# A change to a kernel

A Trainium2 kernel in Tile. Each change is traced through the code before it is run; then its result is given, and at the end why.

## The inputs

From the reference program:

~~~python
kernel_name = 'mk_gnn_preln_d1_gnn_r8_c1a144'
def setup_inputs(seed: int=0):
    np.random.seed(seed)
    _w = jnp.asarray
    def _rec_inputs():
        import jax
        import jax.numpy as jnp
        _gk = jax.random.key(seed)
        x = -0.0005121 + 1.001 * jax.random.normal(jax.random.fold_in(_gk, 1), (12500, 64), jnp.float32)
        _s = jax.random.randint(jax.random.fold_in(_gk, 2), (200000,), 0, 12500, jnp.int32)
        _d = jax.random.randint(jax.random.fold_in(_gk, 3), (200000,), 0, 12500, jnp.int32)
        _loop = jnp.arange(12500, dtype=jnp.int32)
        src = jnp.concatenate([_s, _d, _loop])
        dst = jnp.concatenate([_d, _s, _loop])
        _o = jnp.argsort(dst, stable=True)
        src = src[_o]
        dst = dst[_o]
        edge_attr_32 = -9.77346e-05 + 0.999888 * jax.random.normal(jax.random.fold_in(_gk, 12), (412500, 32), jnp.float32)
        return (x, src, dst, edge_attr_32)
    x, src, dst, edge_attr_32 = _rec_inputs()
    def _L0_gnn_setup():
        import jax, jax.numpy as jnp
        import numpy as np
        N_NODES = 6250
        N_EDGES = 200000
        NODE_DIM = 64
        EDGE_DIM = 32
        UNITS = 64
        def _glorot(key, shape):
            fan_in, fan_out = (shape[0], shape[1])
            lim = jnp.sqrt(6.0 / (fan_in + fan_out))
            return jax.random.uniform(key, shape, jnp.float32, -lim, lim)
        key = jax.random.key(seed)
        ks = jax.random.split(key, 16)
        msg_in = 2 * NODE_DIM + EDGE_DIM
        upd_in = NODE_DIM + UNITS
        return {'node_features': jax.random.normal(ks[0], (N_NODES, NODE_DIM), jnp.float32), 'edge_features': jax.random.normal(ks[1], (N_EDGES, EDGE_DIM), jnp.float32), 'senders': jax.random.randint(ks[2], (N_EDGES,), 0, N_NODES, jnp.int32), 'receivers': jnp.sort(jax.random.randint(ks[3], (N_EDGES,), 0, N_NODES, jnp.int32)), 'W1': _glorot(ks[4], (msg_in, UNITS)), 'b1': jnp.zeros((UNITS,), jnp.float32), 'W2': _glorot(ks[5], (UNITS, UNITS)), 'b2': jnp.zeros((UNITS,), jnp.float32), 'Wa1': _glorot(ks[6], (msg_in, UNITS)), 'ba1': jnp.zeros((UNITS,), jnp.float32), 'Wa2': _glorot(ks[7], (UNITS, 1)), 'ba2': jnp.zeros((1,), jnp.float32), 'Wu1': _glorot(ks[8], (upd_in, UNITS)), 'bu1': jnp.zeros((UNITS,), jnp.float32), 'Wu2': _glorot(ks[9], (UNITS, UNITS)), 'bu2': jnp.zeros((UNITS,), jnp.float32)}
    _L0_gnn_all = _L0_gnn_setup()
    _L0_gnn_in = {k: v for k, v in _L0_gnn_all.items() if k in ('W1', 'b1', 'W2', 'b2', 'Wa1', 'ba1', 'Wa2', 'ba2', 'Wu1', 'bu1', 'Wu2', 'bu2')}
    del _L0_gnn_all
    return {'x': x, 'src': src, 'dst': dst, 'edge_attr_32': edge_attr_32, 'L0_gnn_W1': _L0_gnn_in['W1'], 'L0_gnn_b1': _L0_gnn_in['b1'], 'L0_gnn_W2': _L0_gnn_in['W2'], 'L0_gnn_b2': _L0_gnn_in['b2'], 'L0_gnn_Wa1': _L0_gnn_in['Wa1'], 'L0_gnn_ba1': _L0_gnn_in['ba1'], 'L0_gnn_Wa2': _L0_gnn_in['Wa2'], 'L0_gnn_ba2': _L0_gnn_in['ba2'], 'L0_gnn_Wu1': _L0_gnn_in['Wu1'], 'L0_gnn_bu1': _L0_gnn_in['bu1'], 'L0_gnn_Wu2': _L0_gnn_in['Wu2'], 'L0_gnn_bu2': _L0_gnn_in['bu2']}
~~~

## The kernel

This version passes the check below. Parts that the changes do not touch are left out, as marked.

~~~python
from contextlib import ExitStack
import concourse.bass as bass
import concourse.tile as tile
from concourse import bass_isa, mybir
from concourse._compat import with_exitstack
from concourse.masks import make_identity
F32 = mybir.dt.float32
I32 = mybir.dt.int32
AF = mybir.ActivationFunctionType
ALU = mybir.AluOpType
AX = mybir.AxisListType
ENG = mybir.EngineType
PSUM = bass.MemoryType.PSUM
DRAM = bass.MemoryType.DRAM
P = 128
EP = 128
D = 64
DE = 32
U = 64
C = 2 * U
S1 = U + 1
K = 8
G = 16
R = 32
SHIFT = 8
W = R + SHIFT
WR = 64
H = K // 2
E2 = H * EP
B = 4
# ... lines 31 to 41 stand in the diff
BIG = 3.0e38
UNSET = 1.0e30
PARTS = [("pair", 4 * C), ("we", C), ("bias", C), ("wu2h", 2 * D), ("wa2", U), ("bu2", D), ("w2b", U), ("wu1a", U), ("wu2", D), ("ba2", 1), ("w_bup", 2 * U), ("bu1", 1)]
# ... lines 45 to 51 stand in the diff
    T = src.shape[1]
    NG = T // K
    NP = NB * P
    CB = 14 if NB % 14 == 0 else 2
    full = n_edges // EP
    const = ctx.enter_context(tc.tile_pool(name="const", bufs=1))
# ... lines 58 to 64 stand in the diff
    xb_d = dram.tile([NT, P, NC * D], F32, name="xb_d")
    ident = const.tile([P, P], F32, name="ident")
    make_identity(nc, ident)
    w_all = const.tile([P, sum(n for _, n in PARTS)], F32, name="w_all")
    part, at = {}, 0
    for name, n in PARTS:
        part[name] = w_all[:, at:at + n]
        at += n
    nh = sum(n for _, n in PARTS[:HALVED])
    w_pair = part["pair"].rearrange("p (r n) -> p r n", r=2)
# ... lines 75 to 79 left out
    src_full = const.tile([P, T], I32, name="src_sb")
    src_sb = src_full[:EP]
    base_sb = const.tile([1, NG + 1], I32, name="base_sb")
    iota_w = const.tile([P, 2, W], F32, name="iota_w")
    nc.gpsimd.iota(iota_w, pattern=[[-SHIFT, 2], [1, W]], base=0, channel_multiplier=0,
# ... lines 85 to 91 left out
    nc.gpsimd.affine_select(real, real, pattern=[[-EP, K]], compare_op=ALU.is_ge, fill=0.0,
                            base=n_edges - 1 - (NG - 1) * K * EP, channel_multiplier=-1)
    unreal = const.tile([EP, K], F32, name="unreal")
    nc.vector.tensor_scalar(unreal, real, 1.0, BIG, op0=ALU.subtract, op1=ALU.mult)
    zero = const.tile([P, P], F32, name="zero")
    nc.vector.memset(zero, 0.0)
    dloc = const.tile([EP, T], F32, name="dloc")
    bj = const.tile([P, NG, 2], F32, name="bj")
    hS = const.tile([2 * D, NP + 2 * W], F32, name="hS")
# ... lines 101 to 107 stand in the diff
        x_v = x.rearrange("(p b) d -> p b d", b=NB)
        sizes = [8] + [min(CB, NB - 16 - c) for c in range(0, NB - 16, CB)] + [8] if NB > 16 else [NB]
        chunks = [(sum(sizes[:i]), n) for i, n in enumerate(sizes)]
        xcs = []
        room = hS.shape[1] - NP // 2
        for i, (c, n) in enumerate(chunks):
            at = NP // 2 + i * CB * D
            if (i + 1) * CB * D <= room:
                xc = hS[:, at:at + n * D].rearrange("p (b d) -> p b d", d=D)
            else:
                xc = node.tile([P, CB, D], F32, name="xc", bufs=1)[:, :n, :]
# ... lines 119 to 123 left out
        nc.sync.dma_start(src_full, src)
        nc.sync.dma_start(base_sb[:, :NG], first)
        dst_full = node1.tile([P, T], I32, name="dst_sb")
        nc.sync.dma_start(dst_full, dst)
        dst_sb = dst_full[:EP]
        base_full = node1.tile([P, NG], I32, name="base_p")
        base_p = base_full[:EP]
        nc.sync.dma_start(base_full, bass.AP(tensor=first.tensor, offset=first.offset,
                                             ap=[[0, P], [1, NG]]))
        pin = tc.keep_in_program_order
        def windows():
            pin(nc.vector.tensor_tensor(dloc.rearrange("p (g k) -> p g k", k=K),
                                        dst_sb.rearrange("p (g k) -> p g k", k=K),
                                        base_p[:, :, None].to_broadcast([EP, NG, K]), ALU.subtract))
            last4 = dloc.rearrange("p (g k) -> p g k", k=K)[:, :, H:]
            pin(nc.vector.tensor_scalar(last4, last4, -float(SHIFT), None, op0=ALU.add))
            pin(nc.vector.tensor_tensor(dloc[:, T - K:], dloc[:, T - K:], real, ALU.mult))
            for h in range(2):
                pin(nc.vector.tensor_scalar(bj[:, :, h], base_full, iota_p, float(SHIFT * h),
                                            op0=ALU.add, op1=ALU.add))
            fall = node1.tile([EP, NG - 1], F32, name="fall")
            pin(nc.vector.tensor_tensor(fall, base_p[:, :NG - 1], base_p[:, 1:], ALU.subtract))
# ... lines 146 to 148 left out
        pin(nc.scalar.activation(node1.tile([P, 1], F32, name="spare"), eps, AF.Sqrt))
        xms, sqs, rstds, hs, tss = ({} for _ in range(5))
        def squares(i):
            subtract(i)
            square(i)
        def subtract(i):
            n = chunks[i][1]
            total = node.tile([P, CB], F32, name="total")[:, :n]
            pin(nc.vector.tensor_reduce(total, xcs[i], AX.X, ALU.add))
            xm = xms[i] = node.tile([P, CB, D], F32, name="xm", bufs=3)[:, :n, :]
            pin(nc.vector.scalar_tensor_tensor(xm, total[:, :, None].to_broadcast([P, n, D]), -1.0 / D,
                                               xcs[i], op0=ALU.mult, op1=ALU.add))
        def square(i):
            n = chunks[i][1]
            sq = sqs[i] = node.tile([P, CB, D], F32, name="sq", bufs=3)[:, :n, :]
            pin(nc.scalar.activation(sq, xms[i], AF.Square))
        def totals(i):
            n = chunks[i][1]
            rstd = rstds[i] = node.tile([P, CB], F32, name="rstd")[:, :n]
            pin(nc.vector.tensor_reduce(rstd, sqs.pop(i), AX.X, ALU.add))
        def deviation(i):
            pin(nc.scalar.activation(rstds[i], rstds[i], AF.Sqrt, bias=eps, scale=1.0 / D))
        def normal(i):
            n = chunks[i][1]
            rstd = rstds.pop(i)
            pin(nc.vector.reciprocal(rstd, rstd))
            h = hs[i] = node.tile([P, CB, D], F32, name="h")[:, :n, :]
            pin(nc.vector.scalar_tensor_tensor(h, xms.pop(i), 0.0,
                                               rstd[:, :, None].to_broadcast([P, n, D]),
                                               op0=ALU.max, op1=ALU.mult))
        def transpose(i):
            c, nn = chunks[i]
            h = hs.pop(i)
            pts = []
            for b in range(0, nn, 8):
# ... lines 184 to 188 left out
                pin(nc.scalar.copy(hT[:, q:q + n // 2, :], pt[:, :n // 2, :]))
        def senders(i, first, last):
            c, nn = chunks[i]
            last = min(last, nn)
            if first == 0:
                tss[i] = node.tile([P, CB, C], F32, name="ts")[:, :nn, :]
            ts = tss[i]
            for b in range(first, last, 4):
                m = min(4, last - b)
                pn = node_ps.tile([P, 4, C], F32, name="pn", bufs=4)
                for k in range(0, m, 2):
                    pin(nc.tensor.matmul(pn[:, k:k + 2, :], hT[:, (c + b + k) // 2, :],
                                         w_pair[:, 0], start=True, stop=True))
                pin(nc.scalar.copy(ts[:, b:b + m, :], pn[:, :m, :]))
            if last == nn:
                pin(nc.sync.dma_start(
                    ts_d.rearrange("(p b) f -> p b f", b=NB)[:, c:c + nn, :], tss.pop(i)))
# ... lines 206 to 209 left out
        pin(nc.vector.tensor_scalar(w_all[:, :nh], w_all[:, :nh], 0.5, None, op0=ALU.mult))
        for i in range(nch + 1):
# ... lines 212 to 219 left out
            if i + 2 < nch:
                subtract(i + 2)
# ... lines 222 to 228 left out
        for c, nn in chunks:
            tr = node.tile([P, CB, C], F32, name="tr")[:, :nn, :]
            for b in range(0, nn, 4):
                n = min(4, nn - b)
                pn = node_ps.tile([P, 4, C], F32, name="pn", bufs=4)
                for i in range(0, n, 2):
                    pin(nc.tensor.matmul(pn[:, i:i + 2, :], hT[:, (c + b + i) // 2, :],
                                         w_pair[:, 1], start=True, stop=True))
                pin(nc.vector.tensor_tensor(tr[:, b:b + n, :], pn[:, :n, :],
                                            bias[:, None, :].to_broadcast([P, n, C]), ALU.add))
            pin(nc.scalar.dma_start(
                tr_d[:NP, :].rearrange("(p b) f -> p b f", b=NB)[:, c:c + nn, :], tr))
        pin(nc.scalar.dma_start(tr_d[NP:, :], zero[:WR, :]))
    one_pass(tc, n_edges, locals())
    again = nc.values_load(wrong[0:1, 0:1], min_val=0, max_val=1,
                           skip_runtime_bounds_check_because="it is the outcome of a comparison")
    with tc.If(again > 0, label="again"):
        general(tc, n_edges, locals(), dst[:EP])
def tile_bias(tc, c, first, v, work, ps, bus):
    nc = tc.nc
    pin = tc.keep_in_program_order
    m = min(NC, v["NB"] - c)
    if first:
        bus[c] = work.tile([U, P * NC], F32, name="bu", bufs=1)[:, :P * m]
    elif m <= 4:
        return
    i = 0 if first else 4
# ... lines 256 to 258 left out
    to = bus[c].rearrange("u (h k p b) -> u k h p b", h=2, k=2, b=m // 2)
    for b in range(i, i + n):
# ... lines 261 to 265 left out
        at = b - k * (m // 2)
        pin(nc.vector.tensor_scalar(
            to[:, k, :, :, at:at + 2 * q - 1:2],
            pb[rows, (b - i) // 2:(b - i) // 2 + q, :].rearrange("u q (h p) -> u h p q", h=2),
            v["bu1"][rows], None, op0=ALU.add))
def tile_bias_out(tc, c, v, bus):
    m = min(NC, v["NB"] - c)
# ... lines 273 to 275 left out
def halves(ap, c, n, k, NB):
    return ap.rearrange("(h p b) d -> p h b d", h=2, b=NB)[:, :, c + k * n // 2:c + (k + 1) * n // 2, :]
def tile_rest(tc, c, step, v, work, rest):
    nc = tc.nc
    n = min(NC, v["NB"] - c)
    if step == 0:
        xt = rest[c] = work.tile([P, 4 * P], F32, name="xt", bufs=1)[:, :n * D]
        for k in range(2):
            nc.sync.dma_start(
                xt[k * P // 2:(k + 1) * P // 2].rearrange("p (h b d) -> p h b d", h=2, d=D),
                halves(v["x"], c, n, k, v["NB"]))
    elif step == 1:
        xv = rest[c].rearrange("p (b d) -> p b d", d=D)
        tc.keep_in_program_order(
            nc.vector.tensor_tensor(xv, xv, v["bu2_r"][:, None, :].to_broadcast([P, n, D]), ALU.add))
    else:
        nc.sync.dma_start(v["xb_d"][c // NC, :, :n * D], rest.pop(c))
def one_pass(tc, n_edges, v):
    nc = tc.nc
    NB, T, NG, NP, NT = (v[k] for k in ("NB", "T", "NG", "NP", "NT"))
    ident, iota_w, bj, dloc, src_full, base_sb, real, unreal, far, wrong = (
        v[k] for k in ("ident", "iota_w", "bj", "dloc", "src_full", "base_sb", "real", "unreal",
                       "far", "wrong"))
    ts_d, tr_d, bq_d, xb_d, edge, dst_row = (
        v[k] for k in ("ts_d", "tr_d", "bq_d", "xb_d", "edge", "dst_row"))
    wa2, ba2_c, w2b, wu1a, wu2h, we, gather = (
        v[k] for k in ("wa2", "ba2_c", "w2b", "wu1a", "wu2h", "we", "gather"))
    ACTS, WINS, AHEAD = 8, 3, 2
    starts = list(range(0, NG - 11, B)) + [NG - 11, NG - 9] + list(range(NG - 7, NG))
# ... lines 305 to 307 left out
    pin = tc.keep_in_program_order
    with ExitStack() as ctx:
        keep = ctx.enter_context(tc.tile_pool(name="keep", bufs=1))
        NH = NP // 2
        sums = keep.tile([P, NH + 2 * W], F32, name="sums")
        stand = v["hS"][D:, NH:]
        bases = keep.tile([33, NG + 1], I32, name="bases")
# ... lines 315 to 317 left out
        nc.vector.tensor_scalar(base_lo[:, :NG], base_sb[:, :NG], float(NH), float(W),
                                op0=ALU.min, op1=ALU.add)
        nc.vector.tensor_scalar(base_hi[:, :NG], base_sb[:, :NG], float(W - NH), 0.0,
                                op0=ALU.add, op1=ALU.max)
        nmax = keep.tile([P, NS + 1], F32, name="nmax")
        nc.vector.memset(nmax[:, 0:1], BIG)
        scale = keep.tile([P, NS], F32, name="scale")
        total = keep.tile([P, 1], F32, name="total")
        nc.vector.memset(total, 0.0)
        start = keep.tile([P, 2], F32, name="start")
        nc.vector.memset(start[:, 0:1], 0.0)
        nc.vector.memset(start[:, 1:2], UNSET)
        ones = keep.tile([P, P], F32, name="ones")
        nc.vector.memset(ones, 1.0)
        inv = keep.tile([P, 1], F32, name="inv")
# ... lines 333 to 339 stand in the diff
            nc.vector.memset(pick[D + R * h:D + R * h + 1, h * U:(h + 1) * U], 1.0)
        w2u = keep.tile([S1, 2, U], F32, name="w2u")
        acts = [keep.tile([EP, K, S1], F32, name=f"acts{i}") for i in range(ACTS)]
        for a in acts:
            nc.vector.memset(a[:, :, U:S1], 1.0)
        wins = [keep.tile([P, 2, 2, C], F32, name=f"wins{i}") for i in range(WINS)]
        for w in wins:
            nc.vector.memset(w, 0.0)
            for r in range(2):
                rows = slice(WR + r * DE, WR + (r + 1) * DE)
                nc.vector.tensor_copy(w[rows, :, r, :], we[rows, None, :].to_broadcast([DE, 2, C]))
        with tc.tile_pool(name="work2", bufs=2) as work2, \
# ... lines 352 to 358 stand in the diff
            nc.vector.tensor_copy(w2t, w2t_ps)
            w2u_ps = one_ps.tile([P, 4, P], F32, name="mt")[:S1, 0, :U]
# ... lines 361 to 409 stand in the diff
            def registers(g, engine, at, base=base_sb, top=NP - 1):
                n = min(NQ, NG + (base is not base_sb) - g)
                _, regs = nc.values_load_multi_w_load_instructions(
                    base[0:1, g:g + n], engines=[engine], min_val=0, max_val=top,
                    skip_runtime_bounds_check_because=WHY)
                for i in range(n):
                    at[g + i] = regs[i]
            def load(g):
                t = g * K
                if g % NQ == 0:
# ... lines 420 to 426 stand in the diff
                        in_offset=bass.IndirectOffsetOnAxis(ap=src_full[:rows, t + j:t + j + 1], axis=0))
                if g % NQ == 0:
                    n = min(NQ, NG - g) * E2
                    eo = eos[g // NQ % 2]
                    i = g // NQ % 2
                    db = dbs[i * WR:(i + 1) * WR].bitcast(I32)
                    for i in range(g, min(g + NQ, NG)):
                        e = slice((i - g) * E2, (i - g + 1) * E2)
                        ees[i] = eo[:, e], db[:, e]
                    nc.sync.dma_start(eo[WR:, :n],
                                      edge[:, g * E2:g * E2 + n])
                    for r in range(2):
                        nc.sync.dma_start(
                            db[r * R:(r + 1) * R, :n],
                            bass.AP(tensor=dst_row.tensor, offset=dst_row[r:r + 1, g * E2:].offset,
                                    ap=[[0, R], [1, n]]))
                eo, db = ees.pop(g)
                win = wins[g % WINS]
                for r in range(2):
                    nc.sync.dma_start(win[r * R:(r + 1) * R, :, r, :],
                                      tr_w[bass.ds(at_sp[g], R), :, :])
                for h in range(2):
                    e = slice(h * E2 // 2, (h + 1) * E2 // 2)
                    pin(nc.vector.tensor_scalar(eo[:WR, e], db[:, e], bj[g // NQ % 2 * WR:(g // NQ % 2 + 1) * WR, g, h:h + 1], None,
                                                op0=ALU.is_equal))
# ... lines 452 to 472 stand in the diff
                if g < NG - 1:
                    message()
                att = th[:, :, 0:U]
                pin(nc.vector.scalar_tensor_tensor(att, th[:, :, 0:U], 1.0, gs[:, :, 0:U],
                                                   op0=ALU.add, op1=ALU.mult))
                pin(nc.vector.tensor_tensor(att, att, wa2[:EP, None, :].to_broadcast([EP, K, U]),
                                            ALU.mult))
                k = (g - starts[s]) * K
                pin(nc.vector.tensor_reduce(lgs[s][:, k:k + K], att, AX.X, ALU.add))
                if then:
                    then()
                if g == starts[s] + size[s] - 1:
                    mts[s] = top(s)
                if g == NG - 1:
                    message()
            def top(s):
                n = size[s] * K
                lg = lgs[s]
                pin(nc.vector.tensor_tensor(lg[:, :n], lg[:, :n], ba2_c[:EP].to_broadcast([EP, n]), ALU.add))
                if s == NS - 1:
                    pin(nc.vector.tensor_tensor(lg[:, n - K:n], lg[:, n - K:n], real, ALU.mult))
                    pin(nc.vector.tensor_tensor(lg[:, n - K:n], lg[:, n - K:n], unreal, ALU.add))
                mx = small.tile([EP, 1], F32, name="mx")
                pin(nc.vector.tensor_reduce(mx, lg[:, :n], AX.X, ALU.max))
                mt = one_ps.tile([P, 4, P], F32, name="mt")[:, 0, :EP]
                pin(nc.tensor.transpose(mt, mx.to_broadcast([EP, P]), ident[:EP, :EP]))
                return mt
            def weigh(s):
                n = size[s] * K
                gm = small.tile([P, 1], F32, name="gm")
                pin(nc.vector.tensor_reduce(gm, mts.pop(s), AX.X, ALU.max, negate=True))
                pin(nc.vector.tensor_tensor(nmax[:, s + 1:s + 2], gm, nmax[:, s:s + 1], ALU.min))
                fall = small.tile([P, 1], F32, name="fall")
                pin(nc.vector.tensor_tensor(fall, nmax[:, s + 1:s + 2], nmax[:, s:s + 1], ALU.subtract))
                pin(nc.scalar.activation(scale[:, s:s + 1], fall, AF.Exp))
                p = ps_[s] = small.tile([EP, B * K], F32, name="p")
                psum = small.tile([EP, 1], F32, name="psum")
                pin(nc.scalar.activation(p[:, :n], lgs.pop(s)[:, :n], AF.Exp, bias=nmax[:EP, s + 1:s + 2],
                                         accum_out=psum))
                psums[s] = psum
            def by_node(g):
# ... lines 514 to 524 stand in the diff
                                         start=j == 0, stop=j == K - 1))
# ... lines 526 to 532 stand in the diff
                                     start=True, stop=True))
            def put(g, part=None):
                if g % NQ == 0 and g not in at_lo:
                    registers(g, ENG.DVE, at_lo, base_lo, NH + W)
                    registers(g, ENG.DVE, at_hi, base_hi, NH + W)
                s = batch[g]
                for h, at in enumerate((at_lo, at_hi)):
                    rows, cells = slice(h * U, (h + 1) * U), bass.ds(at[g], W)
                    if part != "stand":
                        pp = pps[g]
                        if g == starts[s]:
                            pin(nc.vector.scalar_tensor_tensor(sums[rows, cells], sums[rows, cells],
                                                               scale[rows, s:s + 1], pp[rows],
                                                               op0=ALU.mult, op1=ALU.add))
                        else:
                            pin(nc.vector.tensor_tensor(sums[rows, cells], sums[rows, cells], pp[rows],
                                                        ALU.add))
                    if part != "sums":
                        pin(nc.vector.tensor_copy(stand[h * R:(h + 1) * R, cells],
                                                  nmax[h * R:(h + 1) * R, s + 1:s + 2].to_broadcast([R, W])))
            assert NB % 2 == 0 and NT <= 13
            bs, xs, spare = {}, {}, {}
            def width(t):
                return min(NC, NB - t * NC)
            def inputs(t):
                n = P // 2 * NC
                if t < 8:
                    i = (t // 4 + (NG - 1) // NQ + 1) % 2
                    bs[t], xs[t] = eos[i][:, t % 4 * n:(t % 4 + 1) * n], hS[:, t * n:(t + 1) * n]
                else:
                    gs = gather.tile([P, K, C], F32, name="gs").rearrange("p k c -> p (k c)")
                    bs[t], xs[t] = gs[:, :n], gs[:, n:]
# ... lines 565 to 573 left out
            def totals(s):
                pin(nc.vector.scalar_tensor_tensor(total[:EP], total[:EP], scale[:EP, s:s + 1], psums.pop(s),
                                                   op0=ALU.mult, op1=ALU.add))
            def sum_up(g):
# ... lines 578 to 582 left out
                    put(two)
                yield
                if one is not None:
                    project(one)
                if g is not None:
                    s = batch[g]
                    weigh_upto(s)
                    if g == starts[s]:
                        totals(s)
# ... lines 592 to 598 stand in the diff
            for g in range(NG):
                more = None
                if done <= g - B - 1 or g >= NG - 14 and done < g - 3 or g >= NG - 8 and done < g - 2 or \
                        g >= NG - 6 and done < g - 1 or g >= NG - 4 and done < g:
                    more, done = sum_up(done), done + 1
                if more and g == NG - 1:
                    next(more)
                begin(g)
                if more and g < NG - 1:
                    next(more)
                if g < 4:
                    w = -(-(NH + 2 * W) // 4)
                    for k, table in enumerate((sums, stand)):
                        piece = table[:, g * w:min((g + 1) * w, NH + 2 * W)]
# ... lines 613 to 625 stand in the diff
                    next(more)
# ... lines 627 to 633 stand in the diff
                    for _ in sum_up(done):
                        pass
                    done += 1
                    if g == starts[batch[g]] + size[batch[g]] - 1:
                        weigh_upto(batch[g])
                for t in {NG - 5: [0, 1], NG - 4: [2, 3], NG - 2: range(4, NT)}.get(g, []):
                    inputs(t)
                if g == min(30, NG):
                    pin(nc.vector.tensor_reduce(far[:, 0:1], dloc, AX.X, ALU.max))
                    pin(nc.vector.tensor_scalar(far[:, 0:1], far[:, 0:1], -float(R - 1), None,
                                                op0=ALU.add))
                if g == min(40, NG):
                    pin(nc.vector.tensor_reduce(far[:, 1:2], dloc, AX.X, ALU.min, negate=True))
                if g == min(46, NG):
                    worst = small.tile([EP, 1], F32, name="worst", bufs=1)
                    pin(nc.vector.tensor_reduce(worst, far, AX.X, ALU.max))
                    worst_ps = one_ps.tile([P, 4, P], F32, name="mt")[:EP, 0, :EP]
                    pin(nc.tensor.transpose(worst_ps, worst.to_broadcast([EP, EP]), ident[:EP, :EP]))
# ... lines 652 to 654 left out
                if g >= 16 and g // 8 - 2 < NT:
# ... lines 656 to 658 left out
                    elif g % 8 in (0, 3, 6):
                        tile_rest(tc, c, g % 8 // 3, v, work2, rest)
            tc.mark_branch_hint_location("again", "LikelyTaken",
                                         engines=[ENG.SP, ENG.DVE, ENG.PE, ENG.Activation])
            two, one = at[1], at[0]
            end(NG - 1, then=lambda: put(two))
            out_of(one)
            weigh_upto(NS - 1)
            totals(NS - 1)
            project(one)
            by_node(NG - 1)
            put(one, "stand")
# ... lines 671 to 677 stand in the diff
            acts_ps = [free_ps[0]]
            sv, fv = (t[:, W:W + NH].rearrange("f (p b) -> f p b", b=NB) for t in (sums, stand))
            facs, ths, pos = {}, {}, {}
            def factor(t):
                n = width(t)
                if t in (1, 2):
                    acts_ps.append(one_ps.tile([P, 4, P], F32, name=(None, "sp", "mt")[t]).rearrange("p k c -> p (k c)"))
                fac = facs[t] = acts_ps[t % 3][:, :P // 2 * n]
                pin(nc.tensor.matmul(fac.rearrange("u (p b) -> u p b", b=n), pick[D:],
                                     fv[:, :, t * NC:t * NC + n], start=True, stop=True))
                pin(nc.scalar.activation(fac, fac, AF.Exp, bias=last, scale=-1.0))
            def first(t):
                n = width(t)
                fac, ut = facs.pop(t), uts[t % 3][:, :P // 2 * n]
                for k in range(2):
                    pin(nc.vector.scalar_tensor_tensor(
# ... lines 694 to 696 left out
                        op0=ALU.mult, op1=ALU.mult))
                pin(nc.gpsimd.tensor_tensor(ut, ut, bs.pop(t), ALU.add))
            def silu(t):
                n = P // 2 * width(t)
                ut, th = uts[t % 3][:, :n], acts_ps[t % 3][:, :n]
                pin(nc.scalar.activation(th, ut, AF.Tanh, scale=0.5))
                pin(nc.vector.scalar_tensor_tensor(ut, th, 1.0, ut, op0=ALU.add, op1=ALU.mult))
            def second(t):
                n = width(t) // 2
                uv = uts[t % 3][:, :P * n].rearrange("u (m i) -> u i m", i=n)
                po = pos[t] = free_ps[1 + t % 2][:, :H * 2 * D].rearrange("p (i h d) -> p i h d", h=2, d=D)[:, :n]
                for i in range(n):
                    pin(nc.tensor.matmul(po[:, i, :, :], uv[:, i], wu2h, start=True, stop=True))
            def rest(t):
                n = width(t)
                res = outs[t % 3][:, :n * D]
                rv, xv = (a.rearrange("p (h i d) -> p i h d", h=2, d=D) for a in (res, xs.pop(t)))
                pin(nc.vector.tensor_tensor(rv, pos.pop(t), xv, ALU.add))
                for k in range(2):
                    nc.sync.dma_start(
                        halves(v["out"], t * NC, n, k, NB),
# ... lines 718 to 725 left out
            for t in range(NT + 2):
                if t < NT:
                    first(t)
# ... lines 729 to 737 left out
def general(tc, n_edges, v, dst):
    nc = tc.nc
    NB, T, NG, NP, CB, full = (v[k] for k in ("NB", "T", "NG", "NP", "CB", "full"))
    ident, src_sb, ts_d, tr_d, edge, dram = (
        v[k] for k in ("ident", "src_sb", "ts_d", "tr_d", "edge", "dram"))
    wa2, ba2_c, bu2_r, w2b, wu1a, wu2, bu_d, w_edge = (
        v[k] for k in ("wa2", "ba2_c", "bu2_r", "w2b", "wu1a", "wu2", "bu_d", "we"))
    with ExitStack() as ctx:
        keep = ctx.enter_context(tc.tile_pool(name="keep_g", bufs=1))
        act_d = dram.tile([EP, T, S1], F32, name="act_d")
        sum_d = [dram.tile([NP + P, S1], F32, name=f"sum_d{r}") for r in range(TABLES)]
        before = keep.tile([EP, EP], F32, name="before")
        nc.vector.memset(before, 1.0)
        nc.gpsimd.affine_select(before, before, pattern=[[-1, EP]], compare_op=ALU.is_gt, fill=0.0,
                                base=0, channel_multiplier=1)
        spare = keep.tile([EP, 1], F32, name="spare")
        nc.gpsimd.iota(spare, pattern=[[0, 1]], base=NP, channel_multiplier=1,
                       allow_small_or_imprecise_dtypes=True)
        dst_sb = v["hS"][:EP, :T].bitcast(I32)
        nc.sync.dma_start(dst_sb, dst)
# ... lines 758 to 762 left out
        rows = (NP + P) // P
# ... lines 764 to 768 left out
        with tc.tile_pool(name="bu_g", bufs=2) as work:
            for t in range(v["NT"]):
                m = min(NC, NB - t * NC)
# ... lines 772 to 775 left out
                for h in range(2):
                    for k in range(2):
                        nc.scalar.copy(
# ... lines 779 to 782 left out
        with tc.tile_pool(name="gather_g", bufs=2) as gather, \
                tc.tile_pool(name="edge_g", bufs=2) as work, \
                tc.tile_pool(name="edge_g_ps", bufs=2, space=PSUM) as edge_ps:
            for g in range(0, T, G):
                ng = min(G, T - g)
                et = work.tile([DE, 2, G // 2 * EP], F32, name="et")
                for r in range(2):
                    nc.sync.dma_start(et[:, r, :ng // 2 * EP],
                                      edge[r * DE:(r + 1) * DE, g // 2 * EP:(g + ng) // 2 * EP])
                act = work.tile([EP, G, S1], F32, name="act")
                nc.vector.memset(act[:, :, U:S1], 1.0)
                for k in range(0, ng, K):
                    gs = gather.tile([EP, K, C], F32, name="gs_g")
                    gd = gather.tile([EP, K, C], F32, name="gd_g")
                    for j in range(K):
                        t = g + k + j
                        for to, table, idx in ((gs, ts_d, src_sb), (gd, tr_d, dst_sb)):
                            nc.gpsimd.indirect_dma_start(
                                out=to[:, j, :], out_offset=None, in_=table[:, :],
                                in_offset=bass.IndirectOffsetOnAxis(ap=idx[:, t:t + 1], axis=0))
                    pe = edge_ps.tile([P, K, C], F32, name="pe_g")[:EP]
# ... lines 804 to 807 left out
                    nc.vector.tensor_tensor(gs, gs, gd, ALU.add)
                    nc.vector.tensor_tensor(gs, pe, gs, ALU.add)
                    nc.scalar.activation(act[:, k:k + K, 0:U], gs[:, :, U:C], AF.Silu, scale=2.0)
                    att = work.tile([EP, K, U], F32, name="att_g")
                    nc.scalar.activation(att, gs[:, :, 0:U], AF.Silu, scale=2.0)
                    nc.vector.tensor_tensor(att, att, wa2[:EP, None, :].to_broadcast([EP, K, U]), ALU.mult)
                    nc.vector.tensor_reduce(logit[:, g + k:g + k + K], att, AX.X, ALU.add)
                nc.sync.dma_start(act_d[:, g:g + ng, :], act[:, :ng, :])
        nc.vector.tensor_scalar(logit, logit, ba2_c[:EP], None, op0=ALU.add)
        if full < T:
            nc.gpsimd.affine_select(logit[:, full:], logit[:, full:], pattern=[[-EP, T - full]],
                                    compare_op=ALU.is_ge, fill=NEG, base=n_edges - 1 - full * EP,
# ... lines 820 to 825 left out
        nc.vector.tensor_scalar(top_all, top_all, -1.0, None, op0=ALU.mult)
# ... lines 827 to 829 left out
        nc.vector.tensor_reduce(total[:EP], logit, AX.X, ALU.add)
        inv = keep.tile([P, 1], F32, name="inv_g")
        nc.gpsimd.partition_all_reduce(inv, total, P, bass_isa.ReduceOp.add)
        nc.vector.reciprocal(inv, inv)
        with tc.tile_pool(name="sums_g", bufs=2) as work, \
                tc.tile_pool(name="sums_g_ps", bufs=2, space=PSUM) as sums_ps:
            for g in range(0, T, G):
# ... lines 837 to 839 left out
                for k in range(0, ng, K):
# ... lines 841 to 843 left out
                    for j in range(K):
                        nc.tensor.transpose(row[:, j, :], dstf[:, t + j:t + j + 1].to_broadcast([EP, EP]),
                                            ident[:EP, :EP])
                    same = work.tile([EP, K, EP], F32, name="same")
                    nc.vector.tensor_tensor(same, row, mine[:, :, None].to_broadcast([EP, K, EP]), ALU.is_equal)
                    weight = work.tile([EP, K, EP], F32, name="weight")
                    nc.vector.tensor_tensor(weight, same,
                                            logit[:, t:t + K, None].to_broadcast([EP, K, EP]), ALU.mult)
                    nc.vector.tensor_tensor(same, same, before[:, None, :].to_broadcast([EP, K, EP]), ALU.mult)
# ... lines 853 to 855 left out
                    nc.vector.tensor_scalar(away, mine, -1.0, spare, op0=ALU.mult, op1=ALU.add)
                    nc.vector.tensor_tensor(away, away, later, ALU.mult)
                    to = work.tile([EP, K], I32, name="to")
                    nc.vector.tensor_tensor(to, away, mine, ALU.add)
# ... lines 860 to 863 left out
                    sm = work.tile([EP, K, S1], F32, name="sm")
                    nc.scalar.copy(sm, ps[:, :, :S1])
                    for j in range(K):
                        nc.gpsimd.indirect_dma_start(
                            out=sum_d[(t + j) % TABLES][:, :],
                            out_offset=bass.IndirectOffsetOnAxis(ap=to[:, j:j + 1], axis=0),
                            in_=sm[:, j, :], in_offset=None, compute_op=ALU.add)
        x_v = v["x"].rearrange("(p b) d -> p b d", b=NB)
        out_v = v["out"].rearrange("(p b) d -> p b d", b=NB)
        sum_v = [s[:NP, :].rearrange("(p b) f -> p b f", b=NB) for s in sum_d]
        with tc.tile_pool(name="upd_g", bufs=2) as work, \
                tc.tile_pool(name="upd_g_ps", bufs=2, space=PSUM) as upd_ps:
            for c in range(0, NB, CB):
# ... lines 877 to 879 left out
                for r in range(1, TABLES):
                    nc.vector.tensor_tensor(part[:, 0], part[:, 0], part[:, r], ALU.add)
# ... lines 882 to 884 left out
                for b in range(0, CB, 4):
# ... lines 886 to 894 left out
                    nc.vector.tensor_scalar(aT[:, :n, :], pg[:, :n, :], inv[:U], None, op0=ALU.mult)
# ... lines 896 to 900 left out
                    nc.vector.tensor_tensor(uT[:, :n, :], pu[:, :n, :], bb[:, :n, :], ALU.add)
# ... lines 902 to 905 left out
                    nc.vector.tensor_tensor(res[:, b:b + n, :], po[:, :n, :],
                                            bu2_r[:, None, :].to_broadcast([P, n, D]), ALU.add)
                nc.vector.tensor_tensor(res, res, xc, ALU.add)
                nc.sync.dma_start(out_v[:, c:c + CB, :], res)
_WEIGHTS = ["W1", "b1", "W2", "b2", "Wa1", "ba1", "Wa2", "ba2", "Wu1", "bu1", "Wu2", "bu2"]
def _laid_out(w):
    import numpy as np
    first = np.concatenate([w["Wa1"], w["W1"]], axis=1)
    part = {k: np.zeros((P, n), np.float32) for k, n in PARTS}
    for r in range(2):
        for h in range(2):
            at = (2 * r + h) * C
            part["pair"][h * D:(h + 1) * D, at:at + C] = first[r * D:(r + 1) * D]
    for r in (0, 64, 96):
        part["we"][r:r + DE] = first[2 * D:]
# ... lines 921 to 932 left out
    return np.concatenate([part[k] for k, _ in PARTS], axis=1)
def kernel(x, src, dst, edge_attr_32, **weights):
    import numpy as np
    import concourse.bacc as bacc
    from concourse.bass_utils import run_bass_kernel_spmd
    x, src, dst, edge = (np.asarray(a) for a in (x, src, dst, edge_attr_32))
    n, e = x.shape[0], src.shape[0]
    nb = -(-n // P)
    t = -(-e // (EP * K)) * K
    def padded(a, rows, mode="constant"):
        return np.pad(a, [(0, rows - a.shape[0])] + [(0, 0)] * (a.ndim - 1), mode=mode)
    dst_row = padded(dst, t * EP, "edge")
# ... lines 945 to 951 stand in the diff
        "edge": np.ascontiguousarray(
            padded(edge, t * EP).reshape(t // 2, 2, EP, DE).transpose(1, 3, 0, 2).reshape(2 * DE, -1)),
    }
    arrays["weights"] = _laid_out({w: np.asarray(weights[f"L0_gnn_{w}"]) for w in _WEIGHTS})
    arrays = {f"in_{k}_dram": v for k, v in arrays.items()}
    nc = bacc.Bacc("TRN2", target_bir_lowering=False, num_devices=1)
    args = [nc.dram_tensor(k, v.shape, mybir.dt.from_np(v.dtype), kind="ExternalInput").ap()
            for k, v in arrays.items()]
    out = nc.dram_tensor("out_0_dram", (nb * P, D), F32, kind="ExternalOutput").ap()
    with tile.TileContext(nc) as tc:
        gnn_kernel(tc, e, *args, out)
    r = run_bass_kernel_spmd(nc, [arrays], core_ids=[0])
    return r.results[0]["out_0_dram"][:n]
~~~

## The check

Each version is built for the chip and then run in the instruction-level simulator with its race detector on. The run must end, and the outputs must be finite and agree with the reference within bounds. A version can fail by a data race, a semaphore race, a deadlock, NaN or inf, wrong values, a read of memory that it has not written, or a refusal by the build. The simulator fills memory that was never written with NaN and refuses most reads of bytes that still belong to an earlier tile. Tile gives a tile its slot at its first write; tiles of one tag take their slots in the order in which the code first writes them, while other ready work may be reordered; a deadlock over slots is found when the kernel is built.

## Change 1, to the kernel above

~~~diff
--- before.py
+++ after.py
@@ -31,11 +31,6 @@
 NQ = 4
 NC = 8
 TABLES = 4
-EVERY = 5
-LEADS = {0: 9, 3: 10}
-SLOTS = ((0, 28), (28, 24), (52, 28), (80, 24), (104, 24))
-FIRST = 10
-ROUND = 12582912.0
 WIDE = 128
 EPS = 1e-5
 NEG = -3.0e38
@@ -45,7 +40,7 @@
 HALVED = 4
 WHY = "a receiver's number; windows past the last node are padded"
 @with_exitstack
-def gnn_kernel(ctx: ExitStack, tc: tile.TileContext, n_edges, x, src, src_row, dst, dst_row, first, edge,
+def gnn_kernel(ctx: ExitStack, tc: tile.TileContext, n_edges, x, src, dst, dst_row, first, edge,
                weights, out):
     nc = tc.nc
     NB = x.shape[0] // P
@@ -58,7 +53,6 @@
     dram = ctx.enter_context(tc.tile_pool(name="dram", bufs=1, space=DRAM))
     ts_d = dram.tile([NP, C], F32, name="ts_d")
     tr_d = dram.tile([NP + WR, C], F32, name="tr_d")
-    list_d = dram.tile([len(LEADS), P, EP], I32, name="list_d")
     bu_d = dram.tile([U, NB, P], F32, name="bu_d")
     NT = -(-NB // NC)
     bq_d = dram.tile([NT, P, P // 2 * NC], F32, name="bq_d")
@@ -101,7 +95,7 @@
     hT = hS[:, :NP // 2].rearrange("d (b p) -> d b p", p=P)
     far = const.tile([EP, 3], F32, name="far")
     wrong = const.tile([EP, 1], I32, name="wrong")
-    gather = ctx.enter_context(tc.tile_pool(name="gather", bufs=7))
+    gather = ctx.enter_context(tc.tile_pool(name="gather", bufs=6))
     with tc.tile_pool(name="node1", bufs=1) as node1, \
             tc.tile_pool(name="node", bufs=2) as node, \
             tc.tile_pool(name="node_ps", bufs=2, space=PSUM) as node_ps:
@@ -333,7 +327,6 @@
         eos = [keep.tile([P, NQ * H * P], F32, name=f"eo{i}") for i in range(2)]
         dbs = keep.tile([P, NQ * H * P], F32, name="dbs")
         hS = v["hS"]
-        w_s = v["w_pair"][:D, 0, :C]
         pick = keep.tile([P, P], F32, name="pick")
         nc.vector.memset(pick, 0.0)
         for h in range(2):
@@ -352,7 +345,7 @@
                 tc.tile_pool(name="small", bufs=3) as small, \
                 tc.tile_pool(name="pre_ps", bufs=AHEAD + 1, space=PSUM) as pre_ps, \
                 tc.tile_pool(name="one_ps", bufs=1, space=PSUM) as one_ps:
-            pes, gss, lgs, ps_, psums, sps, pps, ees, mts, lists, cols = ({} for _ in range(11))
+            pes, gss, lgs, ps_, psums, sps, pps, ees, mts, sms = ({} for _ in range(10))
             w2t_ps = one_ps.tile([P, 4, P], F32, name="mt")[:U, 0, :S1]
             nc.tensor.transpose(w2t_ps, w2b, ident[:S1, :S1])
             w2t = small.tile([U, S1], F32, name="w2t", bufs=1)
@@ -361,49 +354,6 @@
             nc.tensor.matmul(w2u_ps, w2t, wu1a, start=True, stop=True)
             for h in range(2):
                 nc.vector.tensor_copy(w2u[:, h, :], w2u_ps)
-            chosen = [g for g in range(FIRST, NG - 12) if g % EVERY in LEADS]
-            of_phase = {r: [g for g in chosen if g % EVERY == r] for r in LEADS}
-            def column_lists():
-                m = NB // 2
-                for i, (r, gs) in enumerate(of_phase.items()):
-                    n, e = len(gs), (gs[0] * K + K - 1) * EP
-                    num = small.tile([P, EP], I32, name="num", bufs=2)[:n]
-                    nc.sync.dma_start(num, bass.AP(tensor=v["src_row"].tensor,
-                                                   offset=v["src_row"][:, e:].offset,
-                                                   ap=[[EVERY * K * EP, n], [1, EP]]))
-                    to = small.tile([P, EP], I32, name="to", bufs=1)[:n]
-                    near = small.tile([P, EP], F32, name="near", bufs=1)[:n]
-                    column = small.tile([P, EP], I32, name="column", bufs=2)[:n]
-                    pin(nc.vector.tensor_scalar(to, num, 1, None, op0=ALU.logical_shift_right))
-                    pin(nc.vector.tensor_scalar(near, to, 1.0 / m, 0.5 / m - 0.5, op0=ALU.mult, op1=ALU.add))
-                    pin(nc.vector.tensor_scalar(near, near, ROUND, None, op0=ALU.add))
-                    pin(nc.vector.tensor_scalar(near, near, ROUND, float(1 - m * P),
-                                                op0=ALU.subtract, op1=ALU.mult))
-                    pin(nc.vector.scalar_tensor_tensor(near, to, float(P), near, op0=ALU.mult, op1=ALU.add))
-                    pin(nc.vector.tensor_scalar(num, num, 1, None, op0=ALU.bitwise_and))
-                    pin(nc.vector.scalar_tensor_tensor(column, num, float(NH), near, op0=ALU.mult, op1=ALU.add))
-                    nc.sync.dma_start(v["list_d"][i, :n, :], column)
-            def upper(k, n):
-                w = -(-NH // n)
-                a, b = k * w, min((k + 1) * w, NH)
-                nc.sync.dma_start(hS[:D, NH + a:NH + b], hS[D:, a:b])
-            def listed(g):
-                if g in chosen:
-                    to = lists[g] = small.tile([1, EP], I32, name="listed", bufs=3)
-                    nc.sync.dma_start(to, v["list_d"][list(LEADS).index(g % EVERY),
-                                                      (g - of_phase[g % EVERY][0]) // EVERY][None, :])
-            def columns(g, first, n):
-                if first == 0:
-                    cols[g] = small.tile([D, EP], F32, name="cols", bufs=2)
-                _, regs = nc.values_load_multi_w_load_instructions(
-                    lists[g][0:1, first:first + n], engines=[ENG.Activation], min_val=0, max_val=NP - 1,
-                    skip_runtime_bounds_check_because=WHY)
-                for i in range(n):
-                    pin(nc.scalar.copy(cols[g][:, first + i:first + i + 1], hS[:D, bass.ds(regs[i], 1)]))
-            def burst(g, k):
-                for c in range(g, g + 7):
-                    if c in chosen and 0 <= 2 * g + k - (2 * c - LEADS[c % EVERY]) < len(SLOTS):
-                        columns(c, *SLOTS[2 * g + k - (2 * c - LEADS[c % EVERY])])
             at_sp, at_lo, at_hi, bus, rest = {}, {}, {}, {}, {}
             tr_w = bass.AP(tensor=tr_d.tensor, offset=tr_d.offset,
                            ap=[[C, NP + WR - SHIFT], [SHIFT * C, 2], [1, C]])
@@ -420,7 +370,7 @@
                     registers(g, ENG.SP, at_sp)
                 full = gather.tile([P, K, C], F32, name="gs")
                 gs = gss[g] = full[:EP]
-                for j in range(K - (g in chosen)):
+                for j in range(K):
                     rows = WIDE if j == 3 else EP
                     nc.gpsimd.indirect_dma_start(
                         out=full[:rows, j, :], out_offset=None, in_=ts_d[:, :],
@@ -452,21 +402,16 @@
                 pe = pes[g] = pre_ps.tile([P, K, C], F32, name="pe")[:EP]
                 for q in range(H):
                     pin(nc.tensor.matmul(pe[:, 2 * q:2 * q + 2, :], eo[:, q * EP:(q + 1) * EP],
-                                         win[:, q // 2, :, :], start=True,
-                                         stop=q < H - 1 or g not in chosen))
-                if g in chosen:
-                    pin(nc.tensor.matmul(pe[:, K - 1, :], cols.pop(g), w_s, start=False, stop=True))
+                                         win[:, q // 2, :, :], start=True, stop=True))
             def begin(g):
-                n = K - (g in chosen)
-                pin(nc.vector.tensor_tensor(gss[g][:, :n, :], pes[g][:, :n, :], gss[g][:, :n, :], ALU.add))
-                if n < K:
-                    pin(nc.vector.tensor_copy(gss[g][:, n, :], pes[g][:, n, :]))
-                pin(nc.scalar.activation(pes[g], gss[g], AF.Tanh))
+                sm = sms[g] = work2.tile([EP, K, C], F32, name="sm", bufs=3)
+                pin(nc.vector.tensor_tensor(sm, pes[g], gss.pop(g), ALU.add))
+                pin(nc.scalar.activation(pes[g], sm, AF.Tanh))
             def end(g, then=None):
                 s = batch[g]
                 if g == starts[s]:
                     lgs[s] = small.tile([EP, B * K], F32, name="lg")
-                gs, th = gss.pop(g), pes.pop(g)
+                gs, th = sms.pop(g), pes.pop(g)
                 def message():
                     pin(nc.vector.scalar_tensor_tensor(acts[g % ACTS][:, :, 0:U], th[:, :, U:C], 1.0,
                                                        gs[:, :, U:C], op0=ALU.add, op1=ALU.mult))
@@ -514,11 +459,11 @@
                 k = (g - starts[batch[g]]) * K
                 wt = work2.tile([EP, K, W], F32, name="wt")
                 p = ps_[batch[g]]
-                for j in range(K):
-                    pin(nc.vector.tensor_scalar(wt[:, j, :], iota_w[:EP, j // H, :],
-                                                dloc[:, g * K + j:g * K + j + 1],
-                                                p[:, k + j:k + j + 1],
-                                                op0=ALU.is_equal, op1=ALU.mult))
+                places = dloc[:, g * K:(g + 1) * K].rearrange("p (h j) -> p h j", h=2)
+                pin(nc.vector.tensor_tensor(wt.rearrange("p (h j) w -> p h j w", h=2),
+                                            iota_w[:EP, :, None, :].to_broadcast([EP, 2, H, W]),
+                                            places[:, :, :, None].to_broadcast([EP, 2, H, W]), ALU.is_equal))
+                pin(nc.vector.tensor_tensor(wt, wt, p[:, k:k + K, None].to_broadcast([EP, K, W]), ALU.mult))
                 sp = sps[g] = one_ps.tile([P, 4, P], F32, name="sp")[:S1, 0, :W]
                 for j in range(K):
                     pin(nc.tensor.matmul(sp, acts[g % ACTS][:, j, :], wt[:, j, :],
@@ -526,7 +471,7 @@
             def out_of(g):
                 sp = sps[g]
                 ss = sps[g] = work2.tile([S1, W], F32, name="ss")
-                pin(nc.scalar.copy(ss, sp))
+                pin(nc.vector.tensor_copy(ss, sp))
             def project(g):
                 pp = pps[g] = one_ps.tile([P, 4, P], F32, name="mt")[:, 0, :W]
                 pin(nc.tensor.matmul(pp, w2u.rearrange("s h u -> s (h u)"), sps.pop(g),
@@ -592,7 +537,6 @@
                     by_node(g)
                 at[:] = g, one
                 yield
-            column_lists()
             for g in range(AHEAD):
                 load(g)
             done = 0
@@ -613,13 +557,10 @@
                         n = piece.shape[0]
                         pin(nc.scalar.activation(
                             piece, start[:n, k:k + 1].to_broadcast([n, piece.shape[1]]), AF.Copy))
-                    upper(g, 4)
                 if more:
                     next(more)
-                burst(g, 0)
                 if g + AHEAD < NG:
                     load(g + AHEAD)
-                listed(g + 7)
                 if g >= 16 and g // 8 - 2 < NT and g % 8 in (1, 5):
                     tile_bias(tc, (g // 8 - 2) * NC, g % 8 == 1, v, work2, one_ps, bus)
                 if more:
@@ -627,7 +568,6 @@
                 if g == NG - 1:
                     break
                 end(g)
-                burst(g, 1)
                 if batch[g] and g == starts[batch[g]]:
                     weigh_upto(batch[g] - 1)
                 if g in (NG - 15, NG - 9, NG - 7, NG - 5):
@@ -671,7 +611,7 @@
             put(NG - 1, "stand")
             put(one, "sums")
             last = nmax[:, NS:NS + 1]
-            free = [gather.tile([P, K, C], F32, name="gs").rearrange("p k c -> p (k c)") for _ in range(2)]
+            free = [work2.tile([P, K, C], F32, name="sm", bufs=3).rearrange("p k c -> p (k c)") for _ in range(2)]
             free.append(hS[:, 8 * P // 2 * NC:8 * P // 2 * NC + K * C])
             uts, outs = ([f[:, i * P // 2 * NC:(i + 1) * P // 2 * NC] for f in free] for i in range(2))
             free_ps = [pre_ps.tile([P, K, C], F32, name="pe").rearrange("p k c -> p (k c)") for _ in range(3)]
@@ -945,7 +885,6 @@
     arrays = {
         "x": padded(x, nb * P),
         "src": padded(np.ascontiguousarray(padded(src, t * EP).reshape(t, EP).T), P),
-        "src_row": padded(src, t * EP)[None, :],
         "dst": padded(np.ascontiguousarray(dst_row.reshape(t, EP).T), P),
         "dst_row": np.ascontiguousarray(dst_row.reshape(t // 2, 2, EP).transpose(1, 0, 2).reshape(2, -1)),
         "first": np.ascontiguousarray(dst_row[None, ::EP * K]),
~~~

### Trace

1. Hunks in order.
   - The constants EVERY, LEADS, SLOTS, FIRST and ROUND go.
   - The `src_row` parameter and the DRAM tile `list_d` go.
   - Pool `gather` drops from 7 to 6 slots.
   - `w_s` goes, as do the dicts `lists, cols`, and `sms` arrives.
   - `column_lists`, `upper`, `listed`, `columns` and `burst` go, with small tags num, to, near, column, listed and cols.
   - `load` gathers all K columns.
   - `pe` gets no extra matmul.
   - `begin` writes a new work2 tag `sm` with 3 slots, and `end` reads it.
   - `by_node` builds `wt` with two tensor_tensor instructions.
   - `out_of` copies PSUM to SBUF on VectorE.
   - The calls to the removed functions go.
   - The tail's `free` comes from `sm` instead of `gs`.
   - The host entry `src_row` goes.

2. Sizes. NB = 98, NP = 12544, NH = 6272, T = 3224, NG = 403, NT = 13. `starts` has 98 + 2 + 7 = 107 entries, so NS = 107.

3. Arguments. The host dict becomes x, src, dst, dst_row, ..., edge, weights. The signature becomes `x, src, dst, dst_row, first, edge, weights, out`. Both lost `src_row` at the same place, so positional binding still matches. The printed callers of the removed names are all removed; left-out lines cannot be checked for them.

4. SBUF space. `sm` adds 3·8·128·4 = 12288 B. `gather` gives back 4096 B. The small tags give back 1024 + 512 + 512 + 1024 + 1536 + 1024 = 5632 B. Net growth is 2560 B, so the total matters. In bytes per partition, rounded up to 32:
   - const: ident 512, w_all 5408, src 12896, base_sb 1632, iota_w 320, real and unreal 64, zero 512, dloc 12896, bj 3232, hS 50496, far and wrong 64, plus about 32 for iota_p. This is about 88064.
   - gather: 6·4096 = 24576, reaching 112640.
   - keep: sums 25408, bases 1632, nmax and scale 896, total and start 64, ones 512, inv 32, eos 16384, dbs 8192, pick and w2u 1024, acts 16640, wins 6144. This is 76928, reaching 189568.
   - work2: sm 12288, wt 2560, ss 320, bu 4096, xt 2048. This is 21312, reaching 210880.
   - small: lg 384, p 384, mx/gm/fall/psum 384, w2t 288, worst 32. This is 1472, reaching 212352.

   The Trainium skill's SBUF page leaves about 208 KiB = 212992 B after the descriptor scratch. The visible tiles fit with some hundreds of bytes to spare. Left-out lines could hold another small tile, so this stays the thinnest margin.

5. Is all of `gs` written before `begin` reads it? The loop is now `for j in range(K)`, each writing `full[:rows, j, :]` with rows 128 in both cases. All eight columns come from `ts_d`, indexed by `src_full[:, t + j]`. The table holds the projected sender rows that the matmul on hS columns used to recompute for j = 7. Values agree up to rounding.

6. The `pe` group. Each q writes `pe[:, 2q:2q+2, :]`, 256 fp32 = 1024 B, two per bank. Does the second `start=True` damage the first? It clears bits, not data, and nothing accumulates afterwards, since the `start=False` matmul is gone. All K columns are covered by q = 0..3.

7. `begin`: `tensor_tensor(sm, pes[g], gss.pop(g), ALU.add)` has one PSUM and one SBUF input, which VectorE allows. Shapes are [128, 8, 128] each. Tanh then reads sm and overwrites `pes[g]`, ordered behind the add by the dependency on both. `end(g)` pops `sms` and `pes`. It needs `th` and the sum in `gs`: `(th + 1) * gs`, and sm holds that sum. No printed line asks for `gss[g]` after `begin`.

8. Slots of `sm`. Trip g = 0 fills slot 0, read in `end(0)` of the same trip. Trip 200 takes slot 200 % 3 = 2, last read by end(197). Trip 402 begins, the loop breaks, and `end(NG - 1)` after the loop reads it. The two tail tiles need two further slots, whose readers end(400) and end(401) come earlier. Their first writes, in `first(0)` and `first(1)`, come in code order. `free[2]` is hS columns 4096 to 5120; the xs parts in hS end at 8·512 = 4096 and `stand` begins at 6272, so nothing overlaps.

9. Slots of `gather`, now 6. Steady state needs gs(g) and gs(g+1) at begin(g), then gs(g+1) and gs(g+2). At g = NG - 2, `inputs` for t = 8..12 takes five tiles while gs(402), loaded at g = 400, still waits for begin(402). That is 5 + 1 = 6. gs(401) was freed by the add in begin(401), since `end` no longer reads it. The tail takes no gather tiles now. Even a delayed release would be from an instruction earlier in program order, so no cycle closes.

10. `wt`. Output `wt` viewed as [128, 2, 4, 40] is contiguous. Input 0 is iota_w with steps 40, 0, 1, and row h stands for j // H. Input 1 is dloc g·8 + 4h + j with step 0 over w. For j = 5, h = 1 and inner j = 1 give iota_w[:, 1] against dloc[8g + 5], as before. Are three free dims legal here? The DVE page names three 3-D patterns for tensor_tensor, and the kernel's `rv` add already has partition plus i, h and d, none of which merge. The second instruction multiplies by `p[:, k:k+K, None]`, giving the same product of a 0/1 value and p. It reads and writes wt elementwise in place with matching order; tensor_tensor has no two-port mode to disturb that.

11. `out_of` on VectorE: [65, 40] fp32, PSUM to SBUF. Could the pinned order make VectorE wait on something behind it? `sp` of group `one` needs `wt` and `acts` for that group, both written by VectorE during the preceding `by_node` and `end`. In the tail, `out_of(one)` precedes `by_node(NG - 1)`, so the single `sp` slot is released before its next write. `project(one)` reads ss after it. The lines 578 to 582 are not shown, but the function keeps its place, and only its engine changes.

12. Removed code and waits. `upper` wrote hS[:D, NH:], read only by `columns`; both are gone. `stand` is rows D: and is still initialised by the activation copies for g < 4. The register loads on Activation vanish with their readers. PSUM is unchanged: 3·2 + 2 = 8 banks. The hS reuse in `inputs` now has fewer earlier readers.

13. Weighing. No race, uninitialised read or index error was found. The riskiest new access is the tail's reuse of `sm` slots as `uts` and `outs`, closed by `bufs=3` with end(401) as the latest reader of the slots it takes. The residual risk is the SBUF total, which fits by some hundreds of bytes on the printed lines. The forecast is a pass, with refusal for space as the main alternative.

Verdict before the run: it passes the check (chance of passing: 85 in 100).

### Result

The version passed the check.

## Why change 1 passed

A near version deadlocked:

~~~text
DeadlockException: Deadlock detected!
Tile gs_30201 (needed by I-30222, InstTensorScalarPtr from kernel.py::633) is waiting for a slot of tag 'gs' (without tag= or offset=, a tile's tag is its name) of pool 'gather' (bufs=6); all of that tag's slots are held by gs_30082, gs_30085, gs_30088, gs_30091, gs_30094, gs_30200.
If the tiles on a line above must be live at the same time, raise bufs= for their tag or give some of them another tag.
  line 900, in kernel: with tile.TileContext(nc) as tc:
~~~

From that version to this one:

~~~diff
--- before.py
+++ after.py
@@ -612,5 +612,5 @@
             put(one, "sums")
             last = nmax[:, NS:NS + 1]
-            free = [gather.tile([P, K, C], F32, name="gs").rearrange("p k c -> p (k c)") for _ in range(2)]
+            free = [work2.tile([P, K, C], F32, name="sm", bufs=3).rearrange("p k c -> p (k c)") for _ in range(2)]
             free.append(hS[:, 8 * P // 2 * NC:8 * P // 2 * NC + K * C])
             uts, outs = ([f[:, i * P // 2 * NC:(i + 1) * P // 2 * NC] for f in free] for i in range(2))
~~~

The easiest place to break is the tail, where the `gather` pool now has six slots. `inputs` takes a `gs` tile for each of t = 8 to 12, and each must live until `bs.pop(t)` in `first(t)` and `xs.pop(t)` in `rest(t)`. That is five slots held across the start of the tail.

`uts` and `outs` need two further whole tiles. The passing version takes them with `work2.tile([P, K, C], F32, name="sm", bufs=3)`. The slots they need last held the sums of groups 400 and 401, whose reads in `end` come earlier. In `gather` only gs(402) stands beside the five, and `begin(402)` releases it.

The near version took both tiles from `gather`, so 5 + 2 = 7 tiles wanted 6 slots. Its message shows this. `gs_30082` to `gs_30094` are five tiles, likely those of `inputs`, and `gs_30200` is the first tail tile. `gs_30201`, likely `free[1]`, is needed by an `InstTensorScalarPtr`, likely the `scalar_tensor_tensor` of `first(1)`, and waits for a slot. The five are freed only by `rest(8)` to `rest(12)`, which read the `xs` half of each tile and stand behind it in program order.

The rule comes from the message: tiles of one tag that are live together need as many slots. Tile found the cycle while building, so no program reached a chip.

The trace in hindsight. The forecast was right. Step 9 decided it: it counts five `inputs` tiles plus gs(402) as 6 of 6 and adds "The tail takes no gather tiles now", exactly the line in which the near version differs. Step 8 closes the other side, with two free `sm` slots whose last readers are `end(400)` and `end(401)`.

The SBUF sum in step 4 recounts to 212352 B, some hundreds of bytes under about 208 KiB, but covers only tiles that the print names. The pass settles that space doubt, the doubt about left-out callers of removed names in step 3, and the build's acceptance of the operand shapes in step 10. Step 11 rested partly on left-out lines in assuming where `out_of` is called.

To carry over. When a pool loses a slot and a tail reuses its tag as scratch, count the tiles still held for later tail steps plus the new scratch tiles. Check that every reader freeing a needed slot comes before the first write that needs it.
